# A change to a kernel

A Trainium2 kernel in raw Bass. Each change is traced through the code before it is run; then its result is given, and at the end why.

## The inputs

From the reference program:

~~~python
kernel_name = 'mk_hybrid_d1_jaxref_r8_fd46b3'
~~~

The reference program's inputs, by name, type and shape:

~~~text
L0_attn_a_X: float32 [1, 2048, 128]
L0_attn_a_Wq: float32 [4, 128, 128]
L0_attn_a_Wk: float32 [4, 128, 128]
L0_attn_a_Wv: float32 [4, 128, 128]
L0_attn_a_Wg: float32 [4, 128, 128]
L0_attn_a_Wo: float32 [4, 128, 128]
L0_attn_a_W1: float32 [4, 128, 256]
L0_attn_a_W2: float32 [4, 256, 128]
L0_attn_a_ln_scale: float32 [128]
L0_attn_a_ln_bias: float32 [128]
L0_attn_a_gn_scale: float32 [4, 128]
L0_attn_a_gn_bias: float32 [4, 128]
L0_attn_b_conv_w: float32 [128, 1, 4]
L0_attn_b_conv_b: float32 [128]
L0_attn_b_qk_w: float32 [256, 128]
L0_attn_b_v_w: float32 [256, 128]
L0_attn_b_g_w: float32 [256, 128]
L0_attn_b_g_b: float32 [256]
L0_attn_b_o_w: float32 [128, 256]
L0_attn_b_ln_g: float32 [128]
L0_attn_b_ln_b: float32 [128]
L0_attn_b_freqs: float32 [16, 16]
L0_attn_b_gamma: float32 [16, 1, 1]
L0_ffn_gate_w: float32 [8, 128]
L0_ffn_shared_gate: float32 [256, 128]
L0_ffn_shared_up: float32 [256, 128]
L0_ffn_shared_down: float32 [128, 256]
L0_ffn_r_gate: float32 [8, 256, 128]
L0_ffn_r_up: float32 [8, 256, 128]
L0_ffn_r_down: float32 [8, 128, 256]
~~~

## The kernel

This version passes the check below. Parts that the changes do not touch are left out, as marked.

~~~python
from contextlib import ExitStack
import numpy as np
import concourse.bass as bass
from concourse import mybir
ALU = mybir.AluOpType
ACT = mybir.ActivationFunctionType
AX = mybir.AxisListType
F32 = mybir.dt.float32
I32 = mybir.dt.int32
P = 128
T = 2048
NCH = T // P
D = 128
LAYERS, HEADS, DH, FA = 4, 8, 16, 256
QUARTER = HEADS // 2
GROUPS = NCH // 2
STEPS = LAYERS * GROUPS
EPS = 1e-5
RING = 4
# ... lines 20 to 30 left out
    earlier = (np.arange(P)[:, None] < np.arange(P)[None, :]).astype(np.float32)
# ... lines 32 to 35 left out
def retention_tables():
    gam = (np.float32(1.0) - np.exp(np.linspace(np.log(1 / 32), np.log(1 / 64), HEADS))
           .astype(np.float32)).astype(np.float64)
    inv = (np.float32(1.0) / np.power(np.float32(10000.0), np.arange(0, DH, 2, dtype=np.float32)
                                      / np.float32(DH))).astype(np.float32)
# ... lines 41 to 45 left out
    ct = np.zeros((T, 2, HEADS, DH // 2, 2))
    st = np.zeros((T, 2, HEADS, DH // 2, 2))
# ... lines 48 to 53 left out
    head = np.arange(D) // DH
# ... lines 55 to 59 left out
    eye = np.eye(P, dtype=np.float32)
    small = np.concatenate([eye, causal, block, hm, dec, routing_tables()], 1).astype(np.float32)
    return rot, np.ascontiguousarray(small)
def wait(eng, sem, value):
    if isinstance(value, int) and value <= 0:
        return
    eng.wait_ge(sem, value)
# ... lines 67 to 70 left out
def build(nc, a, outs):
    ctx = ExitStack()
    with ctx:
# ... lines 74 to 81 left out
        eye, causal, block = small[:, 0:P], small[:, P:2 * P], small[:, 2 * P:3 * P]
        headmask = small[:, 3 * P:3 * P + QUARTER]
        decay = small[:, 3 * P + QUARTER:3 * P + QUARTER + NCH]
        banks = ctx.enter_context(nc.psum_tensor("banks", [P, 8, 512], F32))
        at = 3 * P + QUARTER + NCH
        route = {}
        for name, n in (("earlier", P), ("ones", P), ("rev", EXPERTS), ("tile_no", TILES),
                        ("restart", EXPERTS * NCH)):
            route[name] = small[:, at:at + n]
            at += n
        ffn_w = {
            "gate": sb("gate_sb", [P, EXPERTS]),
# ... lines 94 to 104 left out
        retention(nc, a, xin, resid, stats, (eye, causal, block, headmask, decay), small, banks,
# ... lines 106 to 108 left out
        ow = {"qk": sb("qk_sb", [P, 256]), "v": sb("v_sb", [P, 2, P]), "g": sb("g_sb", [P, 2, P]),
# ... lines 110 to 112 left out
        with ExitStack() as scratch:
            tables = OscillatorTables(nc, a, tabs, ow, sem, scratch)
            ffn(nc, 0, xin, stats, ffn_w, rows_in, rows_back, token_ids, eye, route, banks, loaded_ffn,
                ffn_sems, tables, None)
        oscillator(nc, a, xin, stats, eye, banks, ow, tabs, ffn_sems)
        ffn(nc, 1, xin, stats, ffn_w, rows_in, rows_back, token_ids, eye, route, banks, loaded_ffn,
            ffn_sems, None, outs)
def rsqrt_steps(eng, v, y, tmp, chain, count, done, out):
    n = count + 1
    eng.tensor_scalar(y.bitcast(I32), v.bitcast(I32), -0.5, SEED, ALU.mult, ALU.add).then_inc(chain, 1)
# ... lines 123 to 144 left out
    eng.scalar_tensor_tensor(out=out, in0=tmp, scalar=5 * STEP_SCALE ** 4, in1=y, op0=ALU.add,
# ... lines 146 to 150 left out
def retention(nc, a, xin, resid, out_stats, consts, small, banks, loaded_x, loaded_small, ffn_w, rows_in,
              token_ids, loaded_ffn):
    eye, causal, block, headmask, decay = consts
    ctx = ExitStack()
    with ctx:
# ... lines 156 to 159 left out
        wqkvg = sb("wqkvg", [P, LAYERS, 4, D])
        wo = sb("wo", [P, LAYERS, D])
        w1 = sb("w1", [P, LAYERS, FA])
        w2 = sb("w2", [P, LAYERS, 2, D])
        rot = sb("rot", [P, 2, NCH, 256])
        lnsb = sb("lnsb", [P, 2])
        gn = sb("gn", [P, 2, LAYERS])
        stats = sb("stats", [P, 4, 6])
        mv = sb("mv", [P, 20, 2])
# ... lines 169 to 179 left out
        xzT = sb("xzT", [P, 4, P])
        cosq = sb("cosq", [P, 2, 256])
        sinq = sb("sinq", [P, 2, 256])
        qk = sb("qk", [P, RING, 2, 2, D])
        qkT = sb("qkT", [P, RING, 2, 2, P])
        qexp = sb("qexp", [P, 2, 2, QUARTER, P])
        ve = sb("ve", [P, RING, 2, 4, 2, 2, DH])
        th = sb("th", [P, RING, 2 * P])
        gate = sb("gate", [P, GROUPS, 2 * P])
# ... lines 189 to 191 left out
        yT = sb("yT", [P, 2, P])
        yc = sb("yc", [P, RING, 2, D])
        sq = sb("sq", [P, 2, D])
        ynT = sb("ynT", [P, 2 * P])
        gyT = sb("gyT", [P, 2, P])
        hT = sb("hT", [P, 2, 2 * P])
        vmean = sb("vmean", [P, LAYERS, HEADS])
        zero_rows = sb("zero_rows", [P, TILES, ROW])
        b_qk, b_vg = banks[:, 0, :], banks[:, 1, :]
        b_att = banks[:, 2:4, :].rearrange("p b (h n) -> p (b h) n", n=P)
        b_y, b_sum, b_xz, b_t = banks[:, 4, :], banks[:, 5, :], banks[:, 6, :], banks[:, 7, :]
        s = {n: sem(n) for n in (
            "loaded_early_x", "loaded_early_rot", "loaded_first", "loaded_w", "loaded_ids", "zeroed", "halved",
            "start_chain", "start_rs", "resid_init",
            "qk_ready", "vg_ready", "qkt_ready", "att_ready", "kv_ready", "y_ready", "ytok_ready",
            "gyt_ready", "wo_ready", "xzt_ready", "w1_ready", "w2_ready",
            "v_mean", "v_centred",
            "qkT_sb", "qexp_act", "att_raw", "yT_sb", "yc_sb", "sq_ready", "ynT_sb", "xzT_sb", "v_sb",
            "hT_sb",
            "rot_sum", "att_masked_rest",
            "rot_ready", "gate_ready", "att_masked", "kv_taken", "state_ready",
            "var_ready", "bn_stats_done", "bn_aggr_done", "rs_chain", "rs_ready", "xz_ready",
            "yn_ready", "gy_ready", "yr_ready", "x_next", "joined")}
# ... lines 215 to 217 left out
        def pair(t, g):
            p2 = (g & (GROUPS - 1)) * 2
            return t[:, bass.ds(p2, 2), :]
        def layer(g):
            return (g >> 3) & (LAYERS - 1)
        LAG = 7
        def run(step):
            def go(eng):
                for t in range(STEPS + LAG):
                    step(t, t % RING, lambda n: 0 <= t - n < STEPS)
            return go
        with nc.Block() as blk:
            @blk.sync
            def _(sp):
                x_by_chunk = a["X"].rearrange("b (c p) d -> p (b c) d", p=P)
                sp.dma_start(xin[:, 0:EARLY], x_by_chunk[:, 0:EARLY]).then_inc(s["loaded_early_x"], 16)
                sp.dma_start(small[:], a["small"]).then_inc(loaded_small, 16)
                for n, name in enumerate(("Wq", "Wk", "Wv", "Wg")):
                    sp.dma_start(wqkvg[:, 0, n, :], a[name][0]).then_inc(s["loaded_first"], 16)
                for at in range(EARLY, NCH, 4):
                    sp.dma_start(rot[:, :, at:at + 4], a["rot"][:, :, at:at + 4]).then_inc(s["loaded_w"], 16)
                for n, name in enumerate(("Wq", "Wk", "Wv", "Wg")):
                    sp.dma_start(wqkvg[:, 1:, n, :], a[name][1:].rearrange("l c d -> c l d")) \
                      .then_inc(s["loaded_w"], 16)
                sp.dma_start(wo[:], a["Wo"].rearrange("l c d -> c l d")).then_inc(s["loaded_w"], 16)
                sp.dma_start(w1[:], a["W1"].rearrange("l c f -> c l f")).then_inc(s["loaded_w"], 16)
                sp.dma_start(w2[:], a["W2"].rearrange("l (f c) d -> c l f d", c=P)).then_inc(s["loaded_w"], 16)
                sp.dma_start(ffn_w["gate"][:], a["gateT"]).then_inc(loaded_ffn, 16)
# ... lines 246 to 254 left out
            def _(act):
                act.dma_start(lnsb[:, 0:1], a["ln_scale"].rearrange("(c o) -> c o", o=1)) \
                   .then_inc(s["loaded_first"], 16)
                act.dma_start(lnsb[:, 1:2], a["ln_bias"].rearrange("(c o) -> c o", o=1)) \
                   .then_inc(s["loaded_first"], 16)
                act.dma_start(xin[:, EARLY:], a["X"].rearrange("b (c p) d -> p (b c) d", p=P)[:, EARLY:]) \
                   .then_inc(loaded_x, 16)
                act.dma_start(rot[:, :, 0:EARLY], a["rot"][:, :, 0:EARLY]).then_inc(s["loaded_early_rot"], 16)
                for n, name in enumerate(("gn_scale", "gn_bias")):
                    act.dma_start(gn[:, n], a[name]).then_inc(s["loaded_w"], 16)
                act.wait_ge(s["loaded_first"], 16 * N_FIRST)
                def raw_scores(g, c):
                    wait(act, s["y_ready"], 2 * g + c - 1)
                    wait(act, s["att_ready"], 2 * g + c + 1)
# ... lines 269 to 283 stand in the diff
                        wait(act, s["gyt_ready"], g + 1)
                        wait(act, s["gy_ready"], g)
                        act.activation(ynT[:], b_xz[:, 0:256], ACT.Identity,
                                       scale=gn[:, 0, layer(g):layer(g) + 1],
                                       bias=gn[:, 1, layer(g):layer(g) + 1]).then_inc(s["ynT_sb"], 1)
                    if on(2):
                        g, v = t - 2, (u - 2) % RING
                        wait(act, s["qkt_ready"], g + 1)
# ... lines 292 to 299 stand in the diff
                        wait(act, s["att_ready"], 2 * g - 2)
                        for hd in range(QUARTER):
# ... lines 302 to 325 stand in the diff
                        for c in range(2):
                            src = b_vg[:, c * P:c * P + P].rearrange("p (q j d) -> p q j d", q=4, j=2)
                            dst = ve[:, v, c].rearrange("p q e j d -> p q (e j) d")[:, :, 0:4:3, :]
                            act.activation(dst, src, ACT.Copy)
# ... lines 330 to 341 stand in the diff
                pool.memset(ve[:], 0.0).then_inc(s["zeroed"], 1)
                pool.memset(state[:], 0.0).then_inc(s["zeroed"], 1)
                pool.memset(zero_rows[:, :, 0:D], 0.0).then_inc(s["zeroed"], 1)
                pool.wait_ge(loaded_small, 16)
                def masked(g, c):
                    wait(pool, s["att_raw"], 2 * g + c + 1)
                    pool.tensor_tensor(att[:, c, HALF:HEADS], att[:, c, HALF:HEADS],
                                       spread(causal.unsqueeze(1), 1, HALF), ALU.mult) \
                        .then_inc(s["att_masked_rest"], 1)
                def step(t, u, on):
                    if t == 4:
                        pool.wait_ge(s["loaded_ids"], 16)
# ... lines 354 to 361 stand in the diff
                    if on(1):
                        g, v = t - 1, (u - 1) % RING
                        wait(pool, s["rot_ready"], g + 1)
                        wait(pool, s["kv_ready"], g - 3)
                        wait(pool, s["qkt_ready"], g - 3)
                        pool.tensor_tensor(qk[:, v].rearrange("p a b c -> p (a b c)"),
                                           cosq[:].rearrange("p a b -> p (a b)"),
# ... lines 369 to 375 stand in the diff
                pe.wait_ge(s["loaded_first"], 16 * N_FIRST)
                pe.wait_ge(loaded_small, 16)
                pe.wait_ge(s["zeroed"], 2)
                def scores(g, v, c):
                    wait(pe, s["qexp_act"], g + 1)
                    wait(pe, s["att_raw"], 2 * g + c)
                    wait(pe, s["att_masked"], 2 * g + c)
                    for hh in range(2):
                        rows = slice(64 * hh, 64 * hh + 64)
                        ins = pe.matmul(b_att[:, 4 * hh:4 * hh + 4, :], qkT[rows, v, 1, c],
                                        qexp[rows, v % 2, c], start=True, stop=True)
                    ins.then_inc(s["att_ready"], 1)
                def outputs(g, v, c):
                    wait(pe, s["state_ready"], 2 * g + c)
                    if c == 0:
                        wait(pe, s["yc_sb"], g)
                    wait(pe, s["att_masked_rest"], 2 * g + c + 1)
                    wait(pe, s["att_masked"], 2 * g + c + 1)
                    out = b_y[:, c * P:c * P + P]
                    pe.matmul(out, state[:, c], qkT[:, v, 0, c], start=True, stop=False,
                              skip_group_check=True)
                    for e in range(2):
                        for q in range(4):
                            ins = pe.matmul(out[32 * q:32 * q + 32, :],
                                            ve[:, v, c, q, e].rearrange("p j d -> p (j d)"),
                                            att[:, c, 2 * q + e, :], start=False, stop=(e == 1),
# ... lines 402 to 455 stand in the diff
                            wait(pe, s["ynT_sb"], t - 4)
                        wait(pe, s["xz_ready"], t + 1)
                        for n in range(lo, hi):
                            ins = pe.transpose(b_xz[:, n * P:n * P + P], xz[:, n], eye)
# ... lines 460 to 466 stand in the diff
                                            wo[:, layer(g), :], start=True, stop=True)
                        ins.then_inc(s["wo_ready"], 1)
                    if on(3):
                        wait(pe, s["yT_sb"], t - 2)
# ... lines 471 to 478 stand in the diff
                            pe.matmul(b_vg[:, c * P:c * P + P], xzT[:, c], wqkvg[:, layer(t), 2, :],
# ... lines 480 to 505 stand in the diff
                dve.memset(mv[:], 1.0).then_inc(s["start_chain"], 1)
                dve.memset(vv[:], 1.0).then_inc(s["start_chain"], 1)
                dve.wait_ge(s["start_chain"], 2)
                def input_statistics(part, lo, hi, links):
                    for c in range(lo, hi):
# ... lines 511 to 513 left out
                    for c in range(lo, hi):
# ... lines 515 to 517 left out
                    dve.tensor_scalar(v0[:, lo:hi], mv0[:, lo:hi, 1], EPS, None, ALU.add) \
                       .then_inc(s["start_chain"], 1)
                    dve.wait_ge(s["start_chain"], links + 3)
                    rsqrt(dve, v0[:, lo:hi], y0[:, lo:hi], t0[:, lo:hi], s["start_chain"], links + 3,
                          s["start_rs"], rs0[:, lo:hi])
                def normalise_input(part, lo, hi):
                    dve.wait_ge(s["start_rs"], part + 1)
                    for c in range(lo, hi):
# ... lines 526 to 529 left out
                def centre_values(part, lo, hi):
                    wv = wqkvg[:, lo:hi, 2, :].rearrange("p l (a d) -> p l a d", d=DH)
                    mean = vmean[:, lo:hi]
                    dve.tensor_reduce(mean, wv, AX.X, ALU.add).then_inc(s["v_mean"], 1)
                    dve.wait_ge(s["v_mean"], part + 1)
                    for l in range(lo, hi):
                        ins = dve.scalar_tensor_tensor(
                            out=wqkvg[:, l, 2, :].rearrange("p (a d) -> p a d", d=DH),
                            in0=spread(vmean[:, l].unsqueeze(2), 2, DH), scalar=-1.0 / DH,
                            in1=wqkvg[:, l, 2, :].rearrange("p (a d) -> p a d", d=DH),
                            op0=ALU.mult, op1=ALU.add)
# ... lines 541 to 547 left out
                def masked(g, c):
                    wait(dve, s["y_ready"], 2 * g + c - 1)
                    wait(dve, s["att_ready"], 2 * g + c + 1)
                    dve.tensor_tensor(att[:, c, 0:HALF], b_att[:, 0:HALF],
                                      spread(causal.unsqueeze(1), 1, HALF), ALU.mult).then_inc(s["att_masked"], 1)
                def chunk_decay(g, c):
                    return decay[:, bass.ds((g & (GROUPS - 1)) * 2 + c, 1)]
                def keys_values(g, c):
                    wait(dve, s["state_ready"], 2 * g + c - 1)
                    wait(dve, s["kv_ready"], g + 1)
                    dve.scalar_tensor_tensor(out=kvm[:, c], in0=b_t[:, c * P:c * P + P],
                                             scalar=chunk_decay(g, c), in1=block,
                                             op0=ALU.mult, op1=ALU.mult).then_inc(s["kv_taken"], 1)
                def new_state(g, c):
                    wait(dve, s["kv_taken"], 2 * g + c + 1)
                    wait(dve, s["state_ready"], 2 * g + c)
                    wait(dve, s["y_ready"], 2 * g + c)
                    dve.scalar_tensor_tensor(out=state[:, 1 - c], in0=state[:, c],
                                             scalar=chunk_decay(g, c), in1=kvm[:, c],
                                             op0=ALU.mult, op1=ALU.add).then_inc(s["state_ready"], 1)
                def gates(g, v):
                    wait(dve, s["v_sb"], g + 1)
                    dve.scalar_tensor_tensor(
                        out=gate[:, g % GROUPS], in0=th[:, v], scalar=1.0, in1=b_vg[:, 256:512],
                        op0=ALU.add, op1=ALU.mult).then_inc(s["gate_ready"], 1)
                def mlp_added(g):
                    wait(dve, s["w2_ready"], g + 1)
                    x0 = pair(resid, g)
                    dve.tensor_tensor(x0, b_sum[:, 0:256].rearrange("p (c d) -> p c d", c=2), x0,
                                      ALU.add).then_inc(s["x_next"], 1)
                def rotate_cos(g):
                    wait(dve, s["rot_sum"], g)
                    wait(dve, s["qk_ready"], g + 1)
                    p2 = (g & (GROUPS - 1)) * 2
                    dve.tensor_tensor(cosq[:], b_qk.rearrange("p (c n) -> p c n", c=2),
                                      rot[:, 0, bass.ds(p2, 2), :], ALU.mult)
                def rotate_sin(g):
                    p2 = (g & (GROUPS - 1)) * 2
                    other = b_qk.rearrange("p (n e) -> p n e", e=2)[:, :, ::-1]
                    dve.tensor_tensor(
                        sinq[:].rearrange("p c (n e) -> p (c n) e", e=2), other,
                        rot[:, 1].rearrange("p c (n e) -> p (c n) e", e=2)[:, bass.ds(p2 * P, 256), :],
                        ALU.mult).then_inc(s["rot_ready"], 1)
                def step(t, u, on):
# ... lines 592 to 598 left out
                        dve.wait_ge(s["loaded_w"], 16 * N_W)
                        centre_values(1, 1, LAYERS)
                    lo, hi = (0 if on(0) else 2), (4 if on(6) else 2)
                    if on(6):
                        g = t - 6
                        x2 = pair(resid, g)
# ... lines 605 to 612 stand in the diff
                            ins = dve.bn_stats(stats[:, c], resid[:, bass.ds((t & 7) * 2 + c, 1), :])
                    if on(6):
                        wait(dve, s["yr_ready"], t - 5)
                        for c in range(2):
                            ins = dve.bn_stats(stats[:, 2 + c],
# ... lines 618 to 632 stand in the diff
                    if on(4):
                        wait(dve, s["var_ready"], t - 3)
                    dve.tensor_scalar(vv[:], mv[:, :, 1], EPS, None, ALU.add).then_inc(s["rs_chain"], 1)
# ... lines 636 to 646 stand in the diff
                    next(newton)
                    if on(3):
                        keys_values(t - 3, 1)
# ... lines 650 to 660 stand in the diff
                        for n in range(lo, hi):
                            g = t if n < 2 else t - 6
                            ins = dve.tensor_scalar(xz[:, n], resid[:, bass.ds((g & 7) * 2 + n % 2, 1), :],
# ... lines 664 to 685 stand in the diff
                            p2 = slice(2 * g, 2 * g + 2)
                            dve.tensor_tensor(xin[:, p2], xin[:, p2], resid[:, p2], ALU.add) \
                               .then_inc(s["joined"], 1)
                            dve.wait_ge(s["joined"], g + 1)
                            for c in range(2 * g, 2 * g + 2):
                                dve.bn_stats(out_stats[:, c], xin[:, c])
                run(step)(dve)
def ffn_semaphores(nc, ctx):
# ... lines 694 to 700 left out
    ring = {n: [ctx.enter_context(nc.semaphore(f"ffn_{n}{r}")) for r in range(RING)]
# ... lines 702 to 710 left out
def ffn(nc, call, x, stats, w, rows_in, rows_back, token_ids, eye, route, banks, loaded_ffn, sems, tables,
# ... lines 712 to 714 left out
    with ctx:
        def sb(name, shape, dt=F32):
            return ctx.enter_context(nc.sbuf_tensor(f"ffn{call}_{name}", shape, dt))
        mv = sb("mv", [P, NCH, 2])
# ... lines 719 to 743 left out
        hr = sb("hr", [P, RING, FE])
        yt = sb("yt", [P, RING, D])
# ... lines 746 to 749 left out
        stored_before = call * 16 * TILES // RING
        def run(step):
            def go(eng):
                for t in range(TILES + LAG):
                    step(t, t % RING, t // RING, lambda lag: 0 <= t - lag < TILES)
            return go
        with nc.Block() as blk:
            @blk.sync
            def _(sp):
# ... lines 759 to 761 left out
                def step(t, u, k, on):
                    if on(0):
                        v = t % XT_RING
                        if t >= XT_RING:
                            sp.wait_ge(stored[u], stored_before + (t - XT_RING) // RING * 16 + 16)
# ... lines 767 to 770 left out
                for r in range(RING):
                    sp.wait_ge(stored[r], stored_before + 16 * TILES // RING)
# ... lines 773 to 784 left out
            def _(pool):
# ... lines 786 to 795 left out
                for j in range(TILES):
                    pool.wait_ge(s["yt_ready"], j + 1)
                    token = xt[:, j % XT_RING, D:ROW].bitcast(mybir.dt.uint32)
                    pool.indirect_dma_start(
                        rows_back, bass.IndirectOffsetOnAxis(ap=token, axis=0),
                        yt[:, j % RING], None).then_inc(stored[j % RING], 16)
            @blk.scalar
            def _(act):
                for b in range(NCH // 4):
                    act.wait_ge(s["xnT_psum"], b + 1)
                    act.activation(xnT[:, 4 * b:4 * b + 4].rearrange("p a b -> p (a b)"), banks[:, b, :],
                                   ACT.Copy).then_inc(s["xnT_ready"], 1)
                act.wait_ge(s["top_ready"], 1)
                act.activation(score[:], top_logit[:], ACT.Tanh, scale=0.5).then_inc(s["score_tanh"], 1)
# ... lines 810 to 816 left out
                def weights(t):
                    e = act.value_load(expert_of[0:1, t:t + 1], min_val=0, max_val=EXPERTS - 1)
                    wait(act, s["y_psum"], t - WT_RING + 1)
                    act.activation(wt[:, t % WT_RING, 0:ACT_COLS], w["routed"][:, bass.ds(e, 1), 0:ACT_COLS],
                                   ACT.Copy).then_inc(s["wt_ready"], 1)
                for t in range(AHEAD):
                    weights(t)
                def step(t, u, k, on):
                    if on(0):
# ... lines 826 to 828 left out
                        act.activation(xtT[:, v], banks[:, v, 0:P], ACT.Copy).then_inc(s["xtT_ready"], 1)
# ... lines 830 to 841 left out
            def _(pe):
                pe.wait_ge(loaded_ffn, 16 * LOADS)
                def transposes(b):
                    for c in range(4 * b, 4 * b + 4):
                        pe.wait_ge(s["xn_ready"], c + 1)
                        ins = pe.transpose(banks[:, b, (c % 4) * P:(c % 4) * P + P], xn[:, c], eye)
                    ins.then_inc(s["xnT_psum"], 1)
                def logits(b):
                    pe.wait_ge(s["xnT_ready"], b + 1)
                    for c in range(4 * b, 4 * b + 4):
                        ins = pe.matmul(banks[:, 4, c * EXPERTS:(c + 1) * EXPERTS], xnT[:, c], w["gate"][:],
# ... lines 853 to 893 left out
                def step(t, u, k, on):
                    if on(0):
# ... lines 896 to 898 left out
                        pe.transpose(banks[:, v, 0:P], xt[:, t % XT_RING, 0:D], eye).then_inc(s["xt_psum"], 1)
# ... lines 900 to 910 left out
                    if on(3):
# ... lines 912 to 914 left out
                        for f in range(2):
                            ins = pe.matmul(banks[:, 4 + v, 0:P], hr[:, j % RING, f * P:f * P + P],
# ... lines 917 to 921 left out
            def _(dve):
                for c in range(NCH):
                    ins = dve.bn_aggr(mv[:, c], stats[:, c])
                ins.then_inc(s["aggr_done"], 1)
                dve.wait_ge(s["aggr_done"], 1)
                dve.tensor_scalar(var[:], mv[:, :, 1], EPS, None, ALU.add).then_inc(s["rs_chain"], 1)
# ... lines 928 to 930 left out
                for c in range(NCH):
                    dve.tensor_scalar(xn[:, c], x[:, c], mv[:, c, 0:1], rs[:, c:c + 1],
# ... lines 933 to 943 left out
                dve.tensor_reduce(top_logit[:], logits, AX.X, ALU.max).then_inc(s["top_ready"], 1)
# ... lines 945 to 957 left out
                def shared_add(b):
                    dve.wait_ge(s["shared_ready"], b + 1)
                    part = x[:, BLK * b:BLK * b + BLK]
                    dve.tensor_tensor(part, part, banks[:, 6, :].rearrange("p (c d) -> p c d", c=BLK),
                                      ALU.add).then_inc(s["shared_added"], 1)
# ... lines 963 to 1013 left out
                def step(t, u, k, on):
                    if on(1):
                        j, v = t - 1, (u + 1) % 2
                        wait(dve, s["silr_ready"], j + 1)
                        wait(dve, s["y_psum"], j - RING + 1)
                        dve.tensor_tensor(hr[:, j % RING], silr[:, v], banks[:, 2 + v, FE:2 * FE], ALU.mult) \
                           .then_inc(s["hr_ready"], 1)
                    if on(3):
                        j, v, r = t - 3, (u + 1) % 2, (u - 3) % RING
                        wait(dve, s["y_psum"], j + 1)
                        wait(dve, stored[r], stored_before + j // RING * 16)
# ... lines 1025 to 1031 left out
                for b in range(NCH // BLK):
                    part = slice(BLK * b, BLK * b + BLK)
                    dve.wait_ge(gathered[b], 16)
                    dve.tensor_tensor(x[:, part], x[:, part], yg[:, part], ALU.add).then_inc(s["added"], 1)
# ... lines 1036 to 1039 left out
def oscillator(nc, a, x, stats, eye, banks, w, tabs, ffn_sems):
# ... lines 1041 to 1045 left out
    with ctx:
# ... lines 1047 to 1049 left out
        mv = sb("mv", [P, NCH, 2])
# ... lines 1051 to 1055 left out
        sq = sb("sq", [P, 4, 256])
# ... lines 1057 to 1069 left out
        on = sb("on", [P, 2, 4, D])
# ... lines 1071 to 1078 left out
        def affine(eng, b):
# ... lines 1080 to 1083 left out
            eng.tensor_tensor(on[:, b % 2], on[:, b % 2], row("ln_b"), ALU.add).then_inc(s["affine"], 1)
        with nc.Block() as blk:
# ... lines 1086 to 1114 left out
            def _(act):
# ... lines 1116 to 1121 left out
                def convolved(b):
                    act.wait_ge(s["conv_ready"], b + 1)
                    act.activation(xc[:, W * b:W * b + W], banks[:, 0, :], ACT.Identity,
                                   bias=w["conv_b"][:, 0:1]).then_inc(s["xc_ready"], 1)
                def squares(b):
                    raw = banks[:, 2:4, :].rearrange("p a b -> p (a b)")
                    act.wait_ge(s["qk_ready"], b + 1)
                    wait(act, s["ss_ready"], b)
                    act.activation(sq[:].rearrange("p a b -> p (a b)"), raw, ACT.Square) \
                       .then_inc(s["sq_ready"], 1)
# ... lines 1132 to 1134 left out
                def gate(b):
                    act.wait_ge(s["g_ready"], b + 1)
                    wait(act, s["m_ready"], b)
                    for f in range(HALF):
                        ins = act.activation(th[:, f], banks[:, 6 + f, :], ACT.Tanh, scale=0.5,
                                             bias=w["g_b"][:, f:f + 1])
# ... lines 1141 to 1162 left out
            def _(pe):
# ... lines 1164 to 1178 left out
                def queries_keys(b):
                    pe.wait_ge(s["xc_ready"], b + 1)
                    if b == 1:
                        pe.wait_ge(s["sq_ready"], 1)
# ... lines 1183 to 1189 left out
                    ins.then_inc(s["qk_ready"], 1)
                def gates(b):
                    wait(pe, s["th_ready"], b)
                    if b == 0:
                        pe.wait_ge(s["xT_ready"], NB)
                    for f in range(HALF):
                        ins = pe.matmul(banks[:, 6 + f, :], w["g"][:, f], xc[:, W * b:W * b + W],
                                        start=True, stop=True)
                    ins.then_inc(s["g_ready"], 1)
# ... lines 1199 to 1204 left out
                def by_channel(b):
                    pe.wait_ge(s["qn_ready"], b + 1)
                    pe.wait_ge(s["sq_ready"], min(b + 2, NB))
# ... lines 1208 to 1250 left out
            def _(dve):
# ... lines 1252 to 1255 left out
                dve.tensor_scalar(var[:], mv[:, :, 1], EPS, None, ALU.add).then_inc(s["rs_chain"], 1)
# ... lines 1257 to 1263 left out
                def gated(b):
# ... lines 1265 to 1267 left out
                    dve.scalar_tensor_tensor(out=m[:], in0=th[:], scalar=1.0, in1=banks[:, 4:6, :],
                                             op0=ALU.add, op1=ALU.mult).then_inc(s["m_ready"], 1)
# ... lines 1270 to 1273 left out
                def summed(b, f):
# ... lines 1275 to 1277 left out
                    dve.tensor_tensor_scan(mem[:, b % 2, f], one[:], m[:, f], first, ALU.mult,
                                           ALU.add).then_inc(s["mem_chain"], 1)
# ... lines 1280 to 1285 left out
                def normalise(b):
                    dve.wait_ge(s["sq_ready"], b + 1)
                    dve.tensor_reduce(ss[:], sq[:].rearrange("p c (a d) -> p (c a) d", d=DH), AX.X,
                                      ALU.add).then_inc(s["ss_ready"], 1)
# ... lines 1290 to 1293 left out
                    newton = rsqrt_steps(dve, ss[:], sy[:], st[:], s["q_chain"], at + 1, s["q_rs"], srs[:])
# ... lines 1295 to 1312 left out
                def norm_out(b, between):
# ... lines 1314 to 1323 left out
                    dve.tensor_scalar(ov[:], omv[:, :, 1], EPS, None, ALU.add).then_inc(s["o_chain"], 1)
# ... lines 1325 to 1335 left out
                def add_out(b):
                    dve.wait_ge(s["affine"], 2 * b + 2)
                    part = x[:, 4 * b:4 * b + 4]
                    dve.tensor_tensor(part, part, on[:, b % 2], ALU.add).then_inc(s["out_ready"], 1)
# ... lines 1340 to 1357 left out
class OscillatorTables:
# ... lines 1359 to 1375 left out
    def load(self, sp):
# ... lines 1377 to 1387 left out
        for f in range(2):
            sp.dma_start(self.rows[0][8 * f:8 * f + 8, :], self.dec[0:P:DH, f, :]).then_inc(self.rows_out, 16)
# ... lines 1390 to 1392 left out
    def load_inverse(self, sp):
# ... lines 1394 to 1397 left out
        for f in range(2):
            for h in range(8):
                sp.dma_start(self.rdec[DH * h:DH * h + DH, f, :],
                             self.rows[1][8 * f + h, :].partition_broadcast(DH)).then_inc(self.spread_in, 16)
# ... lines 1402 to 1452 left out
    def inverse(self, dve):
        flat = self.flat
        dve.wait_ge(self.flat_in, 16)
        dve.tensor_scalar(flat[:], flat[:], 2.0, 1e-6, ALU.mult, ALU.add).then_inc(self.inverted, 1)
        dve.wait_ge(self.inverted, 1)
        dve.reciprocal(flat[:], flat[:]).then_inc(self.inverted, 1)
    def sine(self, act):
        act.wait_ge(self.angles, 1)
        act.wait_ge(self.quarter_set, 1)
        act.activation(self.cos[:], self.cos[:], ACT.Sin, bias=self.quarter[:, 0:1]).then_inc(self.done, 1)
# ... lines 1463 to 1500 left out
~~~

## The check

Each version is built for the chip and then run in the instruction-level simulator with its race detector on. The run must end, and the outputs must be finite and agree with the reference within bounds. A version can fail by a data race, a semaphore race, a deadlock, NaN or inf, wrong values, a read of memory that it has not written, or a refusal by the build. The simulator fills memory that was never written with NaN and refuses most reads of bytes that still belong to an earlier tile.

## Change 1, to the kernel above

~~~diff
--- before.py
+++ after.py
@@ -269,15 +269,19 @@
                     act.activation(att[:, c, HALF:HEADS], b_att[:, HALF:HEADS], ACT.Copy) \
                        .then_inc(s["att_raw"], 1)
                 def step(t, u, on):
+                    if on(3):
+                        raw_scores(t - 3, 1)
                     if on(4):
                         g, v = t - 4, (u - 4) % RING
-                        wait(act, s["gyt_ready"], g - 3)
-                        wait(act, s["ytok_ready"], g + 1)
-                        act.activation(yc[:, v].rearrange("p a b -> p (a b)"), b_y[:, 0:256], ACT.Copy) \
-                           .then_inc(s["yc_sb"], 1)
                         wait(act, s["yc_sb"], g + 1)
                         wait(act, s["var_ready"], g)
                         act.activation(sq[:], yc[:, v], ACT.Square, scale=DH ** -0.5).then_inc(s["sq_ready"], 1)
+                    if on(7):
+                        g = t - 7
+                        wait(act, s["w1_ready"], g + 1)
+                        wait(act, s["w2_ready"], g)
+                        act.activation(hT[:].rearrange("p a b -> p (a b)"), b_t, ACT.Gelu_apprx_tanh) \
+                           .then_inc(s["hT_sb"], 1)
                     if on(5):
                         g = t - 5
                         wait(act, s["halved"], 1)
@@ -292,8 +296,6 @@
                         wait(act, s["y_ready"], 2 * g - 6)
                         act.activation(qkT[:, v].rearrange("p a b c -> p (a b c)"), b_t, ACT.Copy) \
                            .then_inc(s["qkT_sb"], 1)
-                    if on(3):
-                        raw_scores(t - 3, 1)
                     if on(2):
                         g, v = t - 2, (u - 2) % RING
                         wait(act, s["qkT_sb"], g + 1)
@@ -302,24 +304,8 @@
                             ins = act.activation(qexp[:, v % 2, :, hd, :], qkT[:, v, 0], ACT.Copy,
                                                  scale=headmask[:, hd:hd + 1])
                         ins.then_inc(s["qexp_act"], 1)
-                    if on(3):
-                        g = t - 3
-                        wait(act, s["y_ready"], 2 * g + 2)
-                        wait(act, s["ytok_ready"], g)
-                        act.activation(yT[:].rearrange("p a b -> p (a b)"), b_y[:, 0:256], ACT.Copy) \
-                           .then_inc(s["yT_sb"], 1)
-                    lo, hi = (0 if on(0) else 2), (4 if on(6) else 2)
-                    if hi > lo:
-                        wait(act, s["xzt_ready"], t + 1)
-                        if on(7):
-                            wait(act, s["w1_ready"], t - 6)
-                        if on(1):
-                            wait(act, s["qk_ready"], t)
-                        act.activation(xzT[:, lo:hi].rearrange("p a b -> p (a b)"),
-                                       b_xz[:, lo * P:hi * P], ACT.Identity,
-                                       scale=lnsb[:, 0:1], bias=lnsb[:, 1:2]).then_inc(s["xzT_sb"], 1)
-                    if on(0):
-                        g, v = t, u
+                    if on(1):
+                        g, v = t - 1, (u - 1) % RING
                         wait(act, s["vg_ready"], g + 1)
                         wait(act, s["y_ready"], 2 * g - 6)
                         wait(act, s["gate_ready"], g - 3)
@@ -330,12 +316,28 @@
                         act.activation(th[:, v], b_vg[:, 256:512], ACT.Tanh, scale=0.5).then_inc(s["v_sb"], 1)
                     if on(2):
                         raw_scores(t - 2, 0)
-                    if on(6):
-                        g = t - 6
-                        wait(act, s["w1_ready"], g + 1)
-                        wait(act, s["w2_ready"], g)
-                        act.activation(hT[:].rearrange("p a b -> p (a b)"), b_t, ACT.Gelu_apprx_tanh) \
-                           .then_inc(s["hT_sb"], 1)
+                    if on(3):
+                        g = t - 3
+                        wait(act, s["y_ready"], 2 * g + 2)
+                        wait(act, s["ytok_ready"], g)
+                        act.activation(yT[:].rearrange("p a b -> p (a b)"), b_y[:, 0:256], ACT.Copy) \
+                           .then_inc(s["yT_sb"], 1)
+                    lo, hi = (0 if on(0) else 2), (4 if on(6) else 2)
+                    if hi > lo:
+                        wait(act, s["xzt_ready"], t + 1)
+                        if on(1):
+                            wait(act, s["vg_ready"], t)
+                        elif on(7):
+                            wait(act, s["w1_ready"], t - 6)
+                        act.activation(xzT[:, lo:hi].rearrange("p a b -> p (a b)"),
+                                       b_xz[:, lo * P:hi * P], ACT.Identity,
+                                       scale=lnsb[:, 0:1], bias=lnsb[:, 1:2]).then_inc(s["xzT_sb"], 1)
+                    if on(3):
+                        g, v = t - 3, (u - 3) % RING
+                        wait(act, s["gyt_ready"], g - 3)
+                        wait(act, s["ytok_ready"], g + 1)
+                        act.activation(yc[:, v].rearrange("p a b -> p (a b)"), b_y[:, 0:256], ACT.Copy) \
+                           .then_inc(s["yc_sb"], 1)
                 run(step)(act)
             @blk.gpsimd
             def _(pool):
@@ -354,8 +356,6 @@
                         pool.tensor_copy(zero_rows[:, :, D:ROW].bitcast(I32),
                                          token_ids[:, NCH:].unsqueeze(2)) \
                             .then_inc(s["zeroed"], 1)
-                    if on(3):
-                        masked(t - 3, 1)
                     if t == 2:
                         pool.wait_ge(s["loaded_w"], 16 * N_W)
                         pool.tensor_scalar(gn[:], gn[:], 0.5, None, ALU.mult).then_inc(s["halved"], 1)
@@ -369,7 +369,9 @@
                                            sinq[:].rearrange("p a b -> p (a b)"), ALU.add) \
                             .then_inc(s["rot_sum"], 1)
                     if on(2):
-                        masked(t - 2, 0)
+                        masked(t - 2, 1)
+                    if on(1):
+                        masked(t - 1, 0)
                 run(step)(pool)
             @blk.tensor
             def _(pe):
@@ -402,54 +404,8 @@
                                             skip_group_check=True)
                     ins.then_inc(s["y_ready"], 1)
                 def step(t, u, on):
-                    w = (u - 3) % RING
-                    if t == 5:
+                    if t == 4:
                         pe.wait_ge(s["loaded_w"], 16 * N_W)
-                    if on(5):
-                        g, v = t - 5, (u - 5) % RING
-                        wait(pe, s["xzT_sb"], t)
-                        wait(pe, s["yn_ready"], g + 1)
-                        for c in range(2):
-                            ins = pe.transpose(b_xz[:, c * P:c * P + P], yc[:, v, c], eye)
-                        ins.then_inc(s["gyt_ready"], 1)
-                    if on(2):
-                        g, v = t - 2, (u - 2) % RING
-                        if on(7):
-                            wait(pe, s["hT_sb"], t - 6)
-                        elif on(4):
-                            wait(pe, s["kv_taken"], 2 * t - 6)
-                        elif on(3):
-                            wait(pe, s["qkT_sb"], t - 2)
-                        wait(pe, s["rot_sum"], g + 1)
-                        for n in range(4):
-                            ins = pe.transpose(b_t[:, n * P:n * P + P], qk[:, v, n % 2, n // 2], eye)
-                        ins.then_inc(s["qkt_ready"], 1)
-                    if on(7):
-                        g = t - 7
-                        wait(pe, s["yr_ready"], min(t - 5, STEPS))
-                        wait(pe, s["hT_sb"], g + 1)
-                        for c in range(2):
-                            for f in range(2):
-                                ins = pe.matmul(b_sum[:, c * P:c * P + P], hT[:, f, c * P:c * P + P],
-                                                w2[:, layer(g), f, :], start=(f == 0), stop=(f == 1))
-                        ins.then_inc(s["w2_ready"], 1)
-                    if on(3):
-                        scores(t - 3, w, 1)
-                    if on(3):
-                        g = t - 3
-                        wait(pe, s["v_sb"], g + 1)
-                        wait(pe, s["qkT_sb"], min(t - 1, STEPS))
-                        if on(7) and not on(2):
-                            wait(pe, s["hT_sb"], t - 6)
-                        for c in range(2):
-                            plain = ve[:, w, c].rearrange("p q e j d -> p q (e j) d")[:, :, 0:4:3, :]
-                            ins = pe.matmul(b_t[:, c * P:c * P + P], qk[:, w, c, 1], plain,
-                                            start=True, stop=True)
-                        ins.then_inc(s["kv_ready"], 1)
-                    if on(3):
-                        outputs(t - 3, w, 0)
-                    if on(3):
-                        outputs(t - 3, w, 1)
                     lo, hi = (0 if on(0) else 2), (4 if on(6) else 2)
                     if hi > lo:
                         if on(5):
@@ -460,7 +416,10 @@
                         ins.then_inc(s["xzt_ready"], 1)
                     if on(5):
                         g = t - 5
-                        wait(pe, s["x_next"], t - 6)
+                        if on(7):
+                            wait(pe, s["x_next"], t - 6)
+                        else:
+                            wait(pe, s["yr_ready"], g)
                         wait(pe, s["gy_ready"], g + 1)
                         for c in range(2):
                             ins = pe.matmul(b_sum[:, c * P:c * P + P], gyT[:, c],
@@ -471,8 +430,69 @@
                         for c in range(2):
                             ins = pe.transpose(b_y[:, c * P:c * P + P], yT[:, c], eye)
                         ins.then_inc(s["ytok_ready"], 1)
+                    if on(2):
+                        scores(t - 2, (u - 2) % RING, 1)
+                    if on(6):
+                        g = t - 6
+                        if on(3):
+                            wait(pe, s["kv_taken"], 2 * (t - 2))
+                        else:
+                            wait(pe, s["hT_sb"], g)
+                        wait(pe, s["xzT_sb"], t + 1)
+                        for f in range(2):
+                            ins = pe.matmul(b_t[:, 256 * f:256 * f + 256],
+                                            w1[:, layer(g), f * P:f * P + P], xzT[:, 2:4],
+                                            start=True, stop=True)
+                        ins.then_inc(s["w1_ready"], 1)
+                    if on(4):
+                        g, v = t - 4, (u - 4) % RING
+                        if not on(6):
+                            wait(pe, s["xzT_sb"], t + 1)
+                        wait(pe, s["yn_ready"], g + 1)
+                        for c in range(2):
+                            ins = pe.transpose(b_xz[:, c * P:c * P + P], yc[:, v, c], eye)
+                        ins.then_inc(s["gyt_ready"], 1)
                     if on(0):
-                        wait(pe, s["xzT_sb"], t + 1)
+                        if not on(4):
+                            wait(pe, s["xzT_sb"], t + 1)
+                        wait(pe, s["rot_ready"], t)
+                        for c in range(2):
+                            ins = pe.matmul(b_qk[:, 256 * c:256 * c + 256], xzT[:, c],
+                                            wqkvg[:, layer(t), 0:2, :], start=True, stop=True)
+                        ins.then_inc(s["qk_ready"], 1)
+                    if on(1):
+                        g, v = t - 1, (u - 1) % RING
+                        if on(6):
+                            wait(pe, s["hT_sb"], t - 5)
+                        elif on(3):
+                            wait(pe, s["kv_taken"], 2 * (t - 2))
+                        else:
+                            wait(pe, s["qkT_sb"], g)
+                        wait(pe, s["rot_sum"], g + 1)
+                        for n in range(4):
+                            ins = pe.transpose(b_t[:, n * P:n * P + P], qk[:, v, n % 2, n // 2], eye)
+                        ins.then_inc(s["qkt_ready"], 1)
+                    if on(6):
+                        g = t - 6
+                        wait(pe, s["yr_ready"], min(t - 4, STEPS))
+                        if not on(1):
+                            wait(pe, s["hT_sb"], g + 1)
+                        for c in range(2):
+                            for f in range(2):
+                                ins = pe.matmul(b_sum[:, c * P:c * P + P], hT[:, f, c * P:c * P + P],
+                                                w2[:, layer(g), f, :], start=(f == 0), stop=(f == 1))
+                        ins.then_inc(s["w2_ready"], 1)
+                    if on(2):
+                        g, v = t - 2, (u - 2) % RING
+                        if on(1):
+                            wait(pe, s["qkT_sb"], t)
+                        wait(pe, s["v_sb"], g + 1)
+                        for c in range(2):
+                            plain = ve[:, v, c].rearrange("p q e j d -> p q (e j) d")[:, :, 0:4:3, :]
+                            ins = pe.matmul(b_t[:, c * P:c * P + P], qk[:, v, c, 1], plain,
+                                            start=True, stop=True)
+                        ins.then_inc(s["kv_ready"], 1)
+                    if on(0):
                         wait(pe, s["v_centred"], 2 if t >= GROUPS // 2 else 1)
                         wait(pe, s["gate_ready"], t)
                         for c in range(2):
@@ -480,26 +500,12 @@
                                       start=True, stop=True)
                         pe.matmul(b_vg[:, 256:512], wqkvg[:, layer(t), 3, :], xzT[:, 0:2],
                                   start=True, stop=True).then_inc(s["vg_ready"], 1)
-                    if on(6):
-                        if on(3):
-                            wait(pe, s["kv_taken"], 2 * t - 4)
-                        elif on(2):
-                            wait(pe, s["qkT_sb"], min(t - 1, STEPS))
-                        wait(pe, s["xzT_sb"], t + 1)
-                        for f in range(2):
-                            ins = pe.matmul(b_t[:, 256 * f:256 * f + 256],
-                                            w1[:, layer(t - 6), f * P:f * P + P], xzT[:, 2:4],
-                                            start=True, stop=True)
-                        ins.then_inc(s["w1_ready"], 1)
                     if on(2):
-                        scores(t - 2, (u - 2) % RING, 0)
-                    if on(0):
-                        wait(pe, s["rot_ready"], t)
-                        wait(pe, s["xzT_sb"], t + 1)
-                        for c in range(2):
-                            ins = pe.matmul(b_qk[:, 256 * c:256 * c + 256], xzT[:, c],
-                                            wqkvg[:, layer(t), 0:2, :], start=True, stop=True)
-                        ins.then_inc(s["qk_ready"], 1)
+                        outputs(t - 2, (u - 2) % RING, 0)
+                    if on(1):
+                        scores(t - 1, (u - 1) % RING, 0)
+                    if on(2):
+                        outputs(t - 2, (u - 2) % RING, 1)
                 run(step)(pe)
             @blk.vector
             def _(dve):
@@ -605,8 +611,6 @@
                         wait(dve, s["wo_ready"], g + 1)
                         dve.tensor_tensor(x2, b_sum[:, 0:256].rearrange("p (c d) -> p c d", c=2), x2,
                                           ALU.add).then_inc(s["yr_ready"], 1)
-                    if on(3):
-                        masked(t - 3, 0)
                     if on(0):
                         wait(dve, s["x_next"], t - 7)
                         for c in range(2):
@@ -618,15 +622,19 @@
                                                resid[:, bass.ds(((t - 6) & 7) * 2 + c, 1), :])
                     if hi > lo:
                         ins.then_inc(s["bn_stats_done"], 1)
-                    if on(4):
-                        wait(dve, s["sq_ready"], t - 3)
-                        dve.tensor_reduce(mv[:, 4:20, 1], sq[:].rearrange("p c (a d) -> p (c a) d", d=DH),
-                                          AX.X, ALU.add).then_inc(s["var_ready"], 1)
+                    if on(3):
+                        masked(t - 3, 1)
                     if hi > lo:
                         wait(dve, s["bn_stats_done"], t + 1)
                         for n in range(lo, hi):
                             ins = dve.bn_aggr(mv[:, n], stats[:, n])
                         ins.then_inc(s["bn_aggr_done"], 1)
+                    if on(4):
+                        wait(dve, s["sq_ready"], t - 3)
+                        dve.tensor_reduce(mv[:, 4:20, 1], sq[:].rearrange("p c (a d) -> p (c a) d", d=DH),
+                                          AX.X, ALU.add).then_inc(s["var_ready"], 1)
+                    if on(2):
+                        gates(t - 2, (u - 2) % RING)
                     chain = RS_LINKS + 1
                     if hi > lo:
                         wait(dve, s["bn_aggr_done"], t + 1)
@@ -636,11 +644,18 @@
                     dve.wait_ge(s["rs_chain"], chain * t + 1)
                     newton = rsqrt_steps(dve, vv[:], vy[:], vt[:], s["rs_chain"], chain * t + 1,
                                          s["rs_ready"], rs[:])
-                    if on(7):
-                        mlp_added(t - 7)
                     next(newton)
-                    if on(1):
-                        gates(t - 1, (u - 1) % RING)
+                    next(newton)
+                    next(newton)
+                    if on(4):
+                        new_state(t - 4, 1)
+                    next(newton)
+                    if on(5):
+                        g = t - 5
+                        wait(dve, s["ynT_sb"], g + 1)
+                        wait(dve, s["wo_ready"], g)
+                        dve.tensor_tensor(gyT[:].rearrange("p a b -> p (a b)"), ynT[:], gate[:, g % GROUPS],
+                                          ALU.mult).then_inc(s["gy_ready"], 1)
                     next(newton)
                     if on(3):
                         keys_values(t - 3, 0)
@@ -650,11 +665,10 @@
                     next(newton)
                     if on(3):
                         new_state(t - 3, 0)
-                    next(newton)
-                    if on(3):
-                        masked(t - 3, 1)
                     for _ in newton:
                         pass
+                    if on(1):
+                        rotate_cos(t - 1)
                     dve.wait_ge(s["rs_ready"], t + 1)
                     if hi > lo:
                         wait(dve, s["xzt_ready"], t)
@@ -664,22 +678,16 @@
                                                     mv[:, n, 0:1], rs[:, n:n + 1],
                                                     ALU.subtract, ALU.mult)
                         ins.then_inc(s["xz_ready"], 1)
-                    if on(1):
-                        rotate_cos(t - 1)
+                    if on(7):
+                        mlp_added(t - 7)
+                    if on(2):
+                        masked(t - 2, 0)
                     if on(1):
                         rotate_sin(t - 1)
-                    if on(5):
-                        g = t - 5
-                        wait(dve, s["ynT_sb"], g + 1)
-                        wait(dve, s["wo_ready"], g)
-                        dve.tensor_tensor(gyT[:].rearrange("p a b -> p (a b)"), ynT[:], gate[:, g % GROUPS],
-                                          ALU.mult).then_inc(s["gy_ready"], 1)
                     if on(4):
                         yv = yc[:, (u - 4) % RING].rearrange("p c (a d) -> p (c a) d", d=DH)
                         dve.tensor_tensor(yv, yv, spread(rs[:, 4:20].unsqueeze(2), 2, DH), ALU.mult) \
                            .then_inc(s["yn_ready"], 1)
-                    if on(3):
-                        new_state(t - 3, 1)
                     if isinstance(t, int) and t >= STEPS:
                         for g in ([GROUPS - LAG - 1] if t == STEPS else []) + [GROUPS - LAG + t - STEPS]:
                             dve.wait_ge(s["x_next"], STEPS - GROUPS + g + 1)
~~~

### Trace

**Step 1. The diff, hunk by hunk.**
- ACT: `raw_scores(t-3, 1)` moves to the head. `yc` moves from lag 4 to the end at lag 3. Gelu moves from lag 6 to 7, the `ve`/`th` copy from lag 0 to 1. `yT` and `xzT` move later, and `xzT` waits on `vg_ready`, or on `w1_ready` in the tail.
- Pool: `masked(.,1)` goes from lag 3 to 2, `masked(.,0)` from lag 2 to 1, both after the rotary sum.
- PE: `gyt` goes from lag 5 to 4, `qkt` from 2 to 1, `w2` from 7 to 6, `kv` and outputs from 3 to 2, scores c=1 from 3 to 2 and c=0 from 2 to 1. Banks 0 to 7 are reordered and wait conditions rewritten, among them the guards of `b_sum` (bank 5).
- DVE: `masked(.,1)` moves earlier and `masked(.,0)` to lag 2. Gates go from lag 1 to 2, `new_state(.,1)` from lag 3 to 4. `gyT` moves before the xz normalisation and `mlp_added(t-7)` from before it to after it.

**Step 2. Can the new skew deadlock?** Take t=10.
- PE opens with `ynT_sb` 6 and then `xz_ready` 11. DVE step 10 needs `wo_ready` 5, `att_ready` 16, `sq_ready` 7, `v_sb` 9, `ynT_sb` 6, `kv_ready` 8 and `qk_ready` 10. The PE counts come from PE step 9 or earlier. The ACT counts come from ACT step 10 before `yT`, or earlier.
- ACT at step 10 needs `gyt_ready` 6, `qkt_ready` 9 and `vg_ready` 10, all from PE step 9.
- PE then needs `yT_sb` 8 (ACT step 10), `att_masked` 17 (DVE `masked(8, 0)`, step 10), `yn_ready` 7 and `rot_ready` 10 (DVE step 10), and `rot_sum` 10 (Pool step 10).

No cycle appears in this half.

**Step 3. The half that reaches into step 11.**
- PE `qkt(9)` waits `hT_sb` 5. ACT Gelu(4) at step 11 supplies it and needs `w1_ready` 5, issued earlier in PE step 10.
- `w2(4)` waits `yr_ready` 6, the first addition of DVE step 11, which needs `wo_ready` 6 from PE step 10.
- `kv(8)` needs `qkT_sb` 10 from ACT step 11, fed by the `qkt` just issued.
- `vg(10)` needs `gate_ready` 10 from DVE step 11, which needs `v_sb` 10 from ACT step 10.
- `outputs(8, 0)` needs `state_ready` 16, which is `new_state(7, 1)` in DVE step 11. `outputs(8, 1)` needs 17, fed by `kv(8)`.
- Pool `masked(8, 1)` needs `att_raw` 18, from the head of ACT step 11, after `scores(8, 1)`.

Every wait has an earlier producer, so deadlock is closed for the middle. At the start the negative counts vanish through `wait`.

**Step 4. Are `b_att`, `att` and `qexp` reused safely?** `scores` waits for both raw and masked readers (`2 * g + c`). ACT `raw_scores` and DVE `masked` wait `y_ready` `2 * g + c - 1` before they write `att[:, c]`, so the outputs two chunks back have completed; Pool `masked`, which rewrites its half in place, waits `att_raw` `2 * g + c + 1` behind ACT's. `qexp` for g waits `att_ready` `2 * g - 2`, the second scores of g-2, which shares its half. These hold.

**Step 5. Is `b_t` (bank 7) safe?** Its order is w1, `qkt`, `kv`.
- At t=10, w1 waits `kv_taken` 16, and keys_values(7, 1) supplies count 16. `qkt` waits for Gelu, and `kv` waits `qkT_sb` 10.
- At t=33, `on(1)` is false, but w2 waits `hT_sb` 28 before `kv(31)`.
- At t=34, w1 still has `on(3)` and waits `kv_taken` 64.
- From t=35, w1 waits `hT_sb` g.

Bank 7 is ordered to the end.

**Step 6. `b_xz`, `xzT`, `b_y`.** The transposes wait `ynT_sb` t-4 from t=5, and the first `gyt` is at t=4. The next overwrite of `xzT` waits `vg_ready` t. The PE issues qk, and w1 when active, before that vg matmul, and matmuls complete in program order. In the tail, `elif on(7)` waits for w1. `b_y` is rewritten by outputs only after `yc_sb` g, and ytok waits `yT_sb`. No hole is seen.

**Step 7. `b_sum` (bank 5) in the middle.** Writers are wo(t-5) and w2(t-6). Readers are the `yr_ready` addition and `mlp_added`. At t=10, wo(5) waits `x_next` 4, so mlp_added(3) has read w2(3). Then w2(4) waits `yr_ready` 6, so wo(5) has been read. At t=7, wo(2) waits `x_next` 1. At t=5 and 6 no MLP read is pending. Both directions hold while wo runs.

**Step 8. What guards `b_sum` once wo stops?** STEPS is 4·8 = 32 and LAG is 7, so t runs to 38. wo runs through t=36, w2 through t=37.
- PE t=36: wo(31), then w2(30) after `yr_ready` 32, raising `w2_ready` to 31.
- DVE t=37: yr(31), statistics, Newton, xz with `xz_ready` 38, and only then mlp_added(30). It waits `w2_ready` 31, reads bank 5 and raises `x_next` to 31.
- PE t=37: `on(5)` is false, so the `x_next` wait is skipped. The remaining waits are `xz_ready` 38, then `hT_sb` 31 and `xzT_sb` 38 before w1(31), then `yr_ready` min(33, 32) = 32 and `hT_sb` 32 before w2(31). w2(31) writes `b_sum[:, 0:256]`.

**Step 9. Does any indirect path cover mlp_added(30)?** `yr_ready` 32 and `xz_ready` 38 are both raised by DVE instructions ahead of it. ACT `xzT` at t=37 waits `xzt_ready` 38 and `w1_ready` 31. Gelu(31) at t=38 waits `w1_ready` 32 and `w2_ready` 31. All of those are PE increments, and `w2_ready` 31 shows the write of w2(30), not its read. No PE or ACT wait names `x_next` 31 or a later DVE event. Before the change `mlp_added(t - 7)` stood ahead of xz, so `xz_ready` in the last trips carried its completion through `xzT` and w1. Moving it behind xz removed that path.

**Step 10. What the overlap means.** DVE reads bank 5, columns 0:256, while TensorE may write the same columns. The Trainium skill's PSUM page says two engines on one bank and quadrant at once is a collision the hardware does not arbitrate. In ordinary timing the transposes, `xzT`, w1 and Gelu give the read time to finish, so the values would probably be right. That delay is not an ordering.

**Step 11. Weighing.** No deadlock and no unwritten read was found. The left-out DVE lines at the head of `step` cannot add a PE wait, and the printed PE step is complete. The fault is one missing write-after-read edge on `b_sum`, between mlp_added(30) and w2(31), present at t=37 on every run. The forecast is that the race detector reports it. The remaining doubt is whether the detector flags a pair that timing keeps apart.

Verdict before the run: it fails with a data race (chance of passing: 14 in 100).

### Result

The version failed with a data race.

~~~text
PsumBankConflict: PSUM bank conflict (core 0): PE WRITE(banks) and the earlier DVE READ(banks) both use PSUM bank 5, partitions 0-31, and nothing orders them: the earlier instruction is DVE instruction #1265 and engine PE is only synchronized with DVE instructions through #1264.
Prior Instruction I-6676 : DVE TensorTensor wait:S[w2_ready]>=31 out=[dt.float32@resid_set+1536:[[2048, 128], [1, 256]]] in=[dt.float32@banks_set+2560:[[4096, 128], [1, 256]], dt.float32@resid_set+1536:[[2048, 128], [1, 256]]] op=AluOpType.add  update:S[x_next]++1
Current Instruction I-4122 :  PE Matmult wait:S[hT_sb]>=32 out=[dt.float32@banks_set+2560:[[4096, 128], [1, 128]]] in=[dt.float32@w2_set+768:[[1024, 128], [1, 128]], dt.float32@hT_set:[[512, 128], [1, 128]]] start_tensor_calc=True stop_tensor_calc=False tile_size=(128, 128) tile_position=(0, 0) 
~~~

## Trying a fix

Steps 8 and 9 found this fault: DVE I-6676, waiting `w2_ready` 31, is mlp_added(30); PE I-4122, waiting `hT_sb` 32, is the first matmul of w2(31), on bank 5. PE knows DVE only through #1264, not #1265. The repair is an `x_next` 31 wait when wo is absent.

~~~diff
--- before.py
+++ after.py
@@ -476,4 +476,6 @@
                         g = t - 6
                         wait(pe, s["yr_ready"], min(t - 4, STEPS))
+                        if not on(5):
+                            wait(pe, s["x_next"], g)
                         if not on(1):
                             wait(pe, s["hT_sb"], g + 1)
~~~

At t=37 g is 31, and `x_next` 31 is raised by mlp_added(30), so its read of bank 5 precedes w2(31). That addition needs only `w2_ready` 31 from PE t=36 and `xz_ready` 38's own producer, so no cycle arises. At other trips wo already waits `x_next` t-6. The remaining risk is a fault in the last trip or the handover to the next phase that this stop hid. Chance of passing: 90 in 100.

The patched version passed the check.

The run confirms the cure in the simulator, the patched version not having been run on a chip. The wait acts at t=37 alone and gives up only the overlap of w2(31) with that read. The producer of `xz_ready` 38 stands behind DVE step 37's waits for `wo_ready` 32 and `xzt_ready` 37, both raised in PE t=36, so no cycle arises. The forecast's "At other trips" is false at t=6, where wo(1) waits `yr_ready` 1; no MLP read is pending there.

## Why change 1 failed

The rule comes from the message and from the Trainium skill's PSUM page: two engines may use one bank and quadrant only if something orders them. In the earlier kernel `mlp_added` stood before xz, so PE's own `xz_ready` wait covered its read.

On a chip, an overlap would raise the unarbitrated `PSUM_COLLISION`. The chain through transposes, `xzT`, w1 and Gelu makes overlap unlikely but not ordered; not run.

The trace in hindsight. The trace's forecast was right, by the real cause. Steps 8 and 9 decided it.



Step 2's lists are not complete. DVE step 10 also waits `att_ready` 17 and `y_ready` 15 for `masked(8, 0)`, `w2_ready` 4 for `mlp_added(3)`, and `xzt_ready` 10 before xz; PE step 9 supplies all four. ACT step 10 also waits `xzt_ready` 11 and `ytok_ready` 8, which PE step 10 raises ahead of its own waits for `xzT_sb` 11 and `yc_sb` 8, so the conclusion stands. The result settles step 11's doubt: the detector flags the unordered pair. The patched version passed with only this guard added, which supports the closures of steps 2 to 7 in the simulator.

To carry over. When a consumer is moved behind the increment that used to cover it in a skewed pipeline, check the drain trips where a neighbouring stage has stopped: a PSUM guard inside that stage's `if` vanishes while another writer of the bank still runs.
